# Pairwise-dot layout widened to 32 vector slots per sample, with the clears of the folded products removed and the second layer of the tile before the last reordered

A Trainium2 kernel in raw Bass, reviewed for correctness before it was run.

## The reference

~~~python
import numpy as np
import jax
import jax.numpy as jnp
def _softmax(x, axis=-1):
    return jax.nn.softmax(x, axis=axis)
def _gelu(x):
    return jax.nn.gelu(x, approximate=True)
def _silu(x):
    return jax.nn.silu(x)
def _sigmoid(x):
    return jax.nn.sigmoid(x)
def _layernorm(x, axis=-1, eps=1e-05):
    m = jnp.mean(x, axis=axis, keepdims=True)
    v = jnp.var(x, axis=axis, keepdims=True)
    return (x - m) / jnp.sqrt(v + eps)
def _scatter_add(tgt, idx, src, axis=0):
    return tgt.at[idx].add(src)
def _segment_sum(src, seg, n):
    return jax.ops.segment_sum(src, seg, n)
kernel_name = 'mk_dlrm_tower_d1_rec_r8_e1dac8'
def setup_inputs(seed: int=0):
    np.random.seed(seed)
    _w = jnp.asarray
    def _rec_inputs():
        import jax
        import jax.numpy as jnp
        _tk = jax.random.key(seed)
        ids = jnp.stack([jax.random.randint(jax.random.fold_in(_tk, 200 + f), (512,), 0, v, jnp.int32) for f, v in enumerate([1000, 1000, 125000, 12500, 1250, 1250, 1000, 1000, 1000, 1000, 1250, 1000, 1250, 1000, 1000, 1250, 12500, 1000, 12500, 1000, 12500, 1250, 1000, 1250, 1250, 1000])], axis=1)
        tbl_0 = 0.05 * jax.random.normal(jax.random.fold_in(_tk, 500 + 0), (1000, 128), jnp.float32)
        tbl_1 = 0.05 * jax.random.normal(jax.random.fold_in(_tk, 500 + 1), (1000, 128), jnp.float32)
        tbl_2 = 0.05 * jax.random.normal(jax.random.fold_in(_tk, 500 + 2), (125000, 128), jnp.float32)
        tbl_3 = 0.05 * jax.random.normal(jax.random.fold_in(_tk, 500 + 3), (12500, 128), jnp.float32)
        tbl_4 = 0.05 * jax.random.normal(jax.random.fold_in(_tk, 500 + 4), (1250, 128), jnp.float32)
        tbl_5 = 0.05 * jax.random.normal(jax.random.fold_in(_tk, 500 + 5), (1250, 128), jnp.float32)
        tbl_6 = 0.05 * jax.random.normal(jax.random.fold_in(_tk, 500 + 6), (1000, 128), jnp.float32)
        tbl_7 = 0.05 * jax.random.normal(jax.random.fold_in(_tk, 500 + 7), (1000, 128), jnp.float32)
        tbl_8 = 0.05 * jax.random.normal(jax.random.fold_in(_tk, 500 + 8), (1000, 128), jnp.float32)
        tbl_9 = 0.05 * jax.random.normal(jax.random.fold_in(_tk, 500 + 9), (1000, 128), jnp.float32)
        tbl_10 = 0.05 * jax.random.normal(jax.random.fold_in(_tk, 500 + 10), (1250, 128), jnp.float32)
        tbl_11 = 0.05 * jax.random.normal(jax.random.fold_in(_tk, 500 + 11), (1000, 128), jnp.float32)
        tbl_12 = 0.05 * jax.random.normal(jax.random.fold_in(_tk, 500 + 12), (1250, 128), jnp.float32)
        tbl_13 = 0.05 * jax.random.normal(jax.random.fold_in(_tk, 500 + 13), (1000, 128), jnp.float32)
        tbl_14 = 0.05 * jax.random.normal(jax.random.fold_in(_tk, 500 + 14), (1000, 128), jnp.float32)
        tbl_15 = 0.05 * jax.random.normal(jax.random.fold_in(_tk, 500 + 15), (1250, 128), jnp.float32)
        tbl_16 = 0.05 * jax.random.normal(jax.random.fold_in(_tk, 500 + 16), (12500, 128), jnp.float32)
        tbl_17 = 0.05 * jax.random.normal(jax.random.fold_in(_tk, 500 + 17), (1000, 128), jnp.float32)
        tbl_18 = 0.05 * jax.random.normal(jax.random.fold_in(_tk, 500 + 18), (12500, 128), jnp.float32)
        tbl_19 = 0.05 * jax.random.normal(jax.random.fold_in(_tk, 500 + 19), (1000, 128), jnp.float32)
        tbl_20 = 0.05 * jax.random.normal(jax.random.fold_in(_tk, 500 + 20), (12500, 128), jnp.float32)
        tbl_21 = 0.05 * jax.random.normal(jax.random.fold_in(_tk, 500 + 21), (1250, 128), jnp.float32)
        tbl_22 = 0.05 * jax.random.normal(jax.random.fold_in(_tk, 500 + 22), (1000, 128), jnp.float32)
        tbl_23 = 0.05 * jax.random.normal(jax.random.fold_in(_tk, 500 + 23), (1250, 128), jnp.float32)
        tbl_24 = 0.05 * jax.random.normal(jax.random.fold_in(_tk, 500 + 24), (1250, 128), jnp.float32)
        tbl_25 = 0.05 * jax.random.normal(jax.random.fold_in(_tk, 500 + 25), (1000, 128), jnp.float32)
        _rk = jax.random.fold_in(_tk, 7)
        r_dense = -0.000520686 + 1.00062 * jax.random.normal(jax.random.fold_in(_rk, 101), (512, 128), jnp.float32)
        W_top1 = 0.0456912 * jax.random.normal(jax.random.fold_in(_tk, 801), (479, 512), jnp.float32)
        W_top2 = 0.0441942 * jax.random.normal(jax.random.fold_in(_tk, 802), (512, 256), jnp.float32)
        W_top3 = 0.0625 * jax.random.normal(jax.random.fold_in(_tk, 803), (256, 1), jnp.float32)
        b_top1 = jnp.zeros((512,), jnp.float32)
        b_top2 = jnp.zeros((256,), jnp.float32)
        return (r_dense, ids, tbl_0, tbl_1, tbl_2, tbl_3, tbl_4, tbl_5, tbl_6, tbl_7, tbl_8, tbl_9, tbl_10, tbl_11, tbl_12, tbl_13, tbl_14, tbl_15, tbl_16, tbl_17, tbl_18, tbl_19, tbl_20, tbl_21, tbl_22, tbl_23, tbl_24, tbl_25, W_top1, b_top1, W_top2, b_top2, W_top3)
    r_dense, ids, tbl_0, tbl_1, tbl_2, tbl_3, tbl_4, tbl_5, tbl_6, tbl_7, tbl_8, tbl_9, tbl_10, tbl_11, tbl_12, tbl_13, tbl_14, tbl_15, tbl_16, tbl_17, tbl_18, tbl_19, tbl_20, tbl_21, tbl_22, tbl_23, tbl_24, tbl_25, W_top1, b_top1, W_top2, b_top2, W_top3 = _rec_inputs()
    def _L0_rec_setup():
        import jax, jax.numpy as jnp
        import numpy as np
        B, NUM_EMBS, D = (2048, 26, 128)
        key = jax.random.key(seed)
        k1, k2 = jax.random.split(key)
        dense = jax.random.normal(k1, (B, D), dtype=jnp.float32)
        embs = jax.random.normal(k2, (B, NUM_EMBS, D), dtype=jnp.float32)
        return {'dense': dense, 'embs': embs}
    _L0_rec_all = _L0_rec_setup()
    _L0_rec_in = {k: v for k, v in _L0_rec_all.items() if k in ()}
    del _L0_rec_all
    return {'r_dense': r_dense, 'ids': ids, 'tbl_0': tbl_0, 'tbl_1': tbl_1, 'tbl_2': tbl_2, 'tbl_3': tbl_3, 'tbl_4': tbl_4, 'tbl_5': tbl_5, 'tbl_6': tbl_6, 'tbl_7': tbl_7, 'tbl_8': tbl_8, 'tbl_9': tbl_9, 'tbl_10': tbl_10, 'tbl_11': tbl_11, 'tbl_12': tbl_12, 'tbl_13': tbl_13, 'tbl_14': tbl_14, 'tbl_15': tbl_15, 'tbl_16': tbl_16, 'tbl_17': tbl_17, 'tbl_18': tbl_18, 'tbl_19': tbl_19, 'tbl_20': tbl_20, 'tbl_21': tbl_21, 'tbl_22': tbl_22, 'tbl_23': tbl_23, 'tbl_24': tbl_24, 'tbl_25': tbl_25, 'W_top1': W_top1, 'b_top1': b_top1, 'W_top2': W_top2, 'b_top2': b_top2, 'W_top3': W_top3}
def reference(r_dense, ids, tbl_0, tbl_1, tbl_2, tbl_3, tbl_4, tbl_5, tbl_6, tbl_7, tbl_8, tbl_9, tbl_10, tbl_11, tbl_12, tbl_13, tbl_14, tbl_15, tbl_16, tbl_17, tbl_18, tbl_19, tbl_20, tbl_21, tbl_22, tbl_23, tbl_24, tbl_25, W_top1, b_top1, W_top2, b_top2, W_top3):
    import jax
    import jax.numpy as jnp
    def _L0_rec_ref(dense, embs):
        import jax, jax.numpy as jnp
        import numpy as np
        B, NUM_EMBS, D = (2048, 26, 128)
        T = jnp.concatenate([dense[:, None, :], embs], axis=1)
        N = T.shape[1]
        Z = jnp.einsum('bnd,bmd->bnm', T, T)
        iu0, iu1 = jnp.triu_indices(N, k=1)
        return Z[:, iu0, iu1]
    e = jnp.stack([tbl_0[ids[:, 0]], tbl_1[ids[:, 1]], tbl_2[ids[:, 2]], tbl_3[ids[:, 3]], tbl_4[ids[:, 4]], tbl_5[ids[:, 5]], tbl_6[ids[:, 6]], tbl_7[ids[:, 7]], tbl_8[ids[:, 8]], tbl_9[ids[:, 9]], tbl_10[ids[:, 10]], tbl_11[ids[:, 11]], tbl_12[ids[:, 12]], tbl_13[ids[:, 13]], tbl_14[ids[:, 14]], tbl_15[ids[:, 15]], tbl_16[ids[:, 16]], tbl_17[ids[:, 17]], tbl_18[ids[:, 18]], tbl_19[ids[:, 19]], tbl_20[ids[:, 20]], tbl_21[ids[:, 21]], tbl_22[ids[:, 22]], tbl_23[ids[:, 23]], tbl_24[ids[:, 24]], tbl_25[ids[:, 25]]], axis=1)
    z = _L0_rec_ref(r_dense, e)
    z = z.reshape(z.shape[0], -1)
    h = jnp.concatenate([z, r_dense], axis=1)
    h = jnp.maximum(h @ W_top1 + b_top1, 0.0)
    h = jnp.maximum(h @ W_top2 + b_top2, 0.0)
    y = h @ W_top3
    return y
_drawn_inputs = setup_inputs
def setup_inputs(seed=0):
    import zlib
    import numpy as np
    out = dict(_drawn_inputs(seed))
    spreads = {'b_top1': (0.0, 0.1), 'b_top2': (0.0, 0.1)}
    factors = {}
    for name, (base, spread) in spreads.items():
        noise = np.random.default_rng([zlib.crc32(name.encode()), seed]).standard_normal(out[name].shape)
        drawn = base * np.exp(spread * noise) if base else spread * noise
        out[name] = jnp.asarray(drawn.astype(out[name].dtype))
    for name, factor in factors.items():
        out[name] = (out[name] * factor).astype(out[name].dtype)
    return out
~~~

## The kernel before

This version passed the check below.

~~~python
from contextlib import ExitStack
import concourse.bass as bass
from concourse import mybir
F32 = mybir.dt.float32
F32R = mybir.dt.float32r
I32 = mybir.dt.int32
ALU = mybir.AluOpType
ACT = mybir.ActivationFunctionType
P = 128
B = 512
D = 128
NT = B // P
NF = 26
NH = 8
NL = NF - NH
HR = 8
NV = NF + 1
QP = 32
Q = P // QP
NG = P // Q
NPAIR = NV // 2
NPLACE = NPAIR + 1
NJ = -(-NPLACE // Q)
N1, N2 = 512, 256
C1, C2 = N1 // P, N2 // P
TC = 4
HA = 1
HD = HR - HA
RING = 6
RAW = 4
LATE = 2
FILL = (1, 2)
WARM = 13
def fold():
    odd, where = set(), {}
    for k in range(NPLACE):
        for i in range(NV):
            if k == NPAIR:
                j = NV - 1
            elif i == NV - 1:
                continue
            elif i // 2 == k:
                if i == 2 * k:
                    continue
                j = 2 * k
            else:
                j = 2 * k + (i % 2 if i // 2 > k else 1 - i % 2)
            if i == j:
                continue
            if k < NPAIR and j % 2:
                odd.add((k, i))
            assert (min(i, j), max(i, j)) not in where
            where[min(i, j), max(i, j)] = (k, i)
    assert len(where) == NV * (NV - 1) // 2
    return odd, where
def build(nc, ids, ids_small, row_of, take_odd, dense, small, tables, w1z, w1d, b1, w2, b2, w3, out):
    chunks = [list(range(f, min(f + TC, NL))) for f in range(0, NL, TC)]
    NC = len(chunks)
    PS = small[0].shape[0] // HR
    with ExitStack() as ctx:
        def sb(name, shape, dt=F32):
            return ctx.enter_context(nc.sbuf_tensor(name, shape, dt))
        def ps(name, shape):
            return ctx.enter_context(nc.psum_tensor(name, shape, F32))
        def sem(name):
            return ctx.enter_context(nc.semaphore(name))
        idx = sb("idx", [P, NT, NL], I32)
        ids_all = sb("ids_all", [PS, NH, B], I32)
        row_s = sb("row_s", [PS, 2, HR])
        ident = sb("ident", [P, P])
        dn = sb("dn", [P, NT, D])
        rows = sb("rows", [P, NT, NL, D])
        high = sb("high", [PS, 2, HR, D], F32R)
        low = sb("low", [PS, 2, HR, D], F32R)
        hot = sb("hot", [PS, RING, B], F32R)
        hot_a = sb("hot_a", [PS, 2, B], F32R)
        away = sb("away", [PS, 2, B])
        vec = sb("vec", [P, NT, P, NV])
        dnT = sb("dnT", [P, B])
        zT = sb("zT", [P, NT, NJ, P])
        odd_s = sb("odd_s", [P, NJ], I32)
        h1 = sb("h1", [P, C1, P])
        h2 = sb("h2", [P, C2, P])
        y = sb("y", [1, B])
        w1z_s = sb("w1z_s", [P, NJ, N1])
        w1d_s = sb("w1d_s", [P, N1])
        w2_s = sb("w2_s", [P, C1, N2])
        w3_s = sb("w3_s", [P, C2])
        b1_s = sb("b1_s", [P, C1])
        b2_s = sb("b2_s", [P, C2])
        pT = [ps(f"pT{i}", [P, TC, P]) for i in range(2)]
        pZ = ps("pZ", [P, NG, QP])
        pH = [ps(f"pH{i}", [P, 4, P]) for i in range(2)]
        pG = [ps(f"pG{i}", [P, 4, P]) for i in range(2)]
        def raw(o):
            return rows[0:PS, NT - 2 + o // 2 % 2, HR * (o % 2):HR * (o % 2 + 1), :]
        def pick(o):
            banks = [pZ[:, 0:NG // 2, :], pZ[:, NG // 2:NG, :], pG[1]]
            return banks[o % 3].rearrange("p a b -> p (a b)")
        ids_in = sem("ids_in")
        ids_all_in = [sem(f"ids_all_in{o}") for o in range(NH)]
        row_in = sem("row_in")
        raw_in = [sem(f"raw_in{i}") for i in range(RAW)]
        high_done = sem("high_done")
        low_done = sem("low_done")
        hot_done = sem("hot_done")
        away_done = sem("away_done")
        hot_a_done = sem("hot_a_done")
        picked = sem("picked")
        pick_kept = sem("pick_kept")
        dense_in = sem("dense_in")
        w1_in = sem("w1_in")
        small_in = sem("small_in")
        got = [[sem(f"got{t}_{c}") for c in range(NC)] for t in range(NT)]
        id_zero = sem("id_zero")
        id_done = sem("id_done")
        odd_in = sem("odd_in")
        cleared = sem("cleared")
        turned = sem("turned")
        kept = [sem("kept_dve"), sem("kept_act")]
        dotted = sem("dotted")
        even_done = sem("even_done")
        spread = sem("spread")
        sum1 = sem("sum1")
        act1 = [sem("act1_dve"), sem("act1_act")]
        sum2 = sem("sum2")
        act2 = [sem("act2_dve"), sem("act2_act")]
        sum3 = sem("sum3")
        y_done = sem("y_done")
        stored = sem("stored")
        def bank_of(t, c):
            return 1 + t * NC + c
        def copier(n):
            return 1 if n <= NC else n % 2
        def copies_by(e, n):
            return sum(copier(m) == e for m in range(n + 1))
        def between(t, n):
            first = 2
            count = NC - LATE if t == NT - 2 else NC
            return [c for c in range(count) if min(max(c - first, -1), C1 - 1) == n] if t + 1 < NT else []
        def early(o):
            return [c for c in range(NC) if min(c + 1, NH - 1) == o]
        block = ctx.enter_context(nc.Block())
        @block.sync
        def _(sp):
            sp.dma_start(idx[:, :, :], ids).then_inc(ids_in, 16)
            for o in range(NH):
                sp.dma_start(ids_all[:, o:o + 1, :],
                             ids_small[:, o:o + 1, :].broadcast_to([PS, 1, B])).then_inc(ids_all_in[o], 16)
                if o >= RAW:
                    sp.wait_ge(low_done, o - RAW + 1)
                if o:
                    sp.dma_start(raw(o), small[o].rearrange("(p r) d -> p r d", r=HR)).then_inc(raw_in[o % RAW], 16)
                if o == 1:
                    sp.dma_start(dn[:, :, :], dense.rearrange("(t p) d -> p t d", p=P)).then_inc(dense_in, 16)
            sp.dma_start(odd_s[:, :], take_odd).then_inc(odd_in, 16)
            sp.dma_start(w1z_s[:, :, :], w1z).then_inc(w1_in, 16)
            sp.dma_start(w1d_s[:, :], w1d).then_inc(w1_in, 16)
            sp.dma_start(w2_s[:, :, :], w2.rearrange("(k p) n -> p k n", p=P)).then_inc(small_in, 16)
            sp.dma_start(w3_s[:, :], w3).then_inc(small_in, 16)
            sp.dma_start(b1_s[:, :], b1).then_inc(small_in, 16)
            sp.dma_start(b2_s[:, :], b2).then_inc(small_in, 16)
            sp.wait_ge(y_done, NT)
            sp.dma_start(out, y[:, :]).then_inc(stored, 16)
            sp.wait_ge(stored, 16)
        @block.gpsimd
        def _(pool):
            pool.memset(ident[:, :], 1.0).then_inc(id_zero, 1)
            pool.wait_ge(id_zero, 1)
            pool.affine_select(out=ident[:, :], in_=ident[:, :], compare_op=ALU.is_equal, fill=0.0, base=0,
                               pattern=[[-1, P]], channel_multiplier=1).then_inc(id_done, 1)
            pool.wait_ge(ids_in, 16)
            for t in range(NT):
                if t == NT - 2:
                    pool.wait_ge(low_done, NH)
                for c in range(NC):
                    for f in chunks[c]:
                        pool.indirect_dma_start(
                            rows[:, t, f, :], None, tables[f],
                            bass.IndirectOffsetOnAxis(ap=idx[:, t, f:f + 1], axis=0)).then_inc(got[t][c], 16)
        @block.tensor
        def _(pe):
            def turn(t, c):
                n = bank_of(t, c)
                pe.wait_ge(got[t][c], 16 * len(chunks[c]))
                if n >= 2:
                    e = copier(n - 2)
                    pe.wait_ge(kept[e], copies_by(e, n - 2))
                for k, f in enumerate(chunks[c]):
                    last = pe.transpose(pT[n % 2][:, k, :], rows[:, t, f, :], ident[:, :])
                last.then_inc(turned, 1)
            def pick_rows(o):
                if o >= 3:
                    pe.wait_ge(pick_kept, o - 2)
                pe.wait_ge(low_done, o + 1)
                for k in range(HR):
                    if k < HD:
                        pe.wait_ge(hot_done, o * HD + k + 1)
                        block = hot[:, (o * HD + k) % RING, :]
                    else:
                        pe.wait_ge(hot_a_done, o * HA + k - HD + 1)
                        block = hot_a[:, (o * HA + k - HD) % 2, :]
                    for part in (high, low):
                        last = pe.matmul(pick(o), part[:, o % 2, k, :], block,
                                         start=(k == 0 and part is high), stop=(k == HR - 1 and part is low))
                    last.then_inc(picked, 1)
            def dots(t, q):
                if q == 0:
                    for e in range(2):
                        pe.wait_ge(kept[e], copies_by(e, bank_of(t, NC - 1)))
                    if t == 0:
                        pe.wait_ge(pick_kept, NH)
                if t:
                    pe.wait_ge(spread, (t - 1) * Q + q + 1)
                for g in range(NG):
                    v = vec[:, t, q * NG + g, :]
                    last = pe.matmul(pZ[QP * q:QP * q + NV, g, 0:NV], v, v, start=True, stop=True)
                last.then_inc(dotted, 1)
            def layer1_dense(t):
                if t == 0:
                    pe.wait_ge(w1_in, 32)
                else:
                    for e in range(2):
                        pe.wait_ge(act1[e], 2 * t)
                for n in range(C1):
                    pe.matmul(pH[n // 2][:, n % 2, :], w1d_s[:, n * P:(n + 1) * P], dnT[:, t * P:(t + 1) * P],
                              start=(n % 2 == 0), stop=False, skip_group_check=True)
            def layer1(t, n):
                if n == 0:
                    pe.wait_ge(spread, (t + 1) * Q)
                for j in range(NJ):
                    last = pe.matmul(pH[n // 2][:, n % 2, :], w1z_s[:, j, n * P:(n + 1) * P], zT[:, t, j, :],
                                     start=False, stop=(j == NJ - 1), skip_group_check=True)
                if n % 2:
                    last.then_inc(sum1, 1)
            def layer2(t, part=None):
                if part == 1:
                    pass
                elif t == 0:
                    pe.wait_ge(small_in, 64)
                else:
                    pe.wait_ge(act2[1], t)
                    pe.wait_ge(y_done, t)
                for k in range(C1) if part is None else range(C1 // 2 * part, C1 // 2 * (part + 1)):
                    pe.wait_ge(act1[k // 2], 2 * t + k % 2 + 1)
                    for n in range(C2):
                        last = pe.matmul(pG[n][:, 0, :], w2_s[:, k, n * P:(n + 1) * P], h1[:, k, :],
                                         start=(k == 0), stop=(k == C1 - 1))
                        if k == C1 - 1:
                            last.then_inc(sum2, 1)
            def layer3(t):
                for k in range(C2):
                    pe.wait_ge(act2[k], t + 1)
                    last = pe.matmul(pG[0][0:1, 1, :], w3_s[:, k:k + 1], h2[:, k, :],
                                     start=(k == 0), stop=(k == C2 - 1))
                last.then_inc(sum3, 1)
            pe.wait_ge(id_done, 1)
            for n in range(WARM):
                pe.matmul(pT[0][:, 0, :], ident[:, :], ident[:, :], start=True, stop=True)
            for o in range(NH):
                pick_rows(o)
                if o == 0:
                    pe.wait_ge(dense_in, 16)
                    for t in range(NT):
                        last = pe.transpose(pT[0][:, t, :], dn[:, t, :], ident[:, :])
                    last.then_inc(turned, 1)
                for c in early(o):
                    turn(0, c)
            for t in range(NT):
                if t == 0:
                    layer1_dense(t)
                if t == NT - 1:
                    turn(t, NC - 2)
                    layer2(t - 1, 0)
                    turn(t, NC - 1)
                    layer2(t - 1, 1)
                for q in range(Q):
                    dots(t, q)
                    if q in FILL and t == 0:
                        turn(1, FILL.index(q))
                    elif q == FILL[0] and t < NT - 1:
                        layer1_dense(t)
                    elif q == FILL[1] and t < NT - 1:
                        layer2(t - 1, 0)
                if t == NT - 1:
                    layer1_dense(t)
                    layer3(t - 1)
                elif t:
                    layer2(t - 1, 1)
                for c in between(t, -1):
                    if t:
                        turn(t + 1, c)
                for n in range(C1):
                    layer1(t, n)
                    if n == 0 and 0 < t < NT - 1:
                        layer3(t - 1)
                    for c in between(t, n):
                        turn(t + 1, c)
            layer2(NT - 1)
            layer3(NT - 1)
        def product_part(t, q, g, odd):
            w = len(range(g, NPAIR if odd else NPLACE, Q))
            c = 2 * g + odd
            to = zT[QP * g:QP * g + NV, t, 0:w, q * NG:(q + 1) * NG]
            of = pZ[QP * q:QP * q + NV, :, c:c + 2 * Q * (w - 1) + 1:2 * Q]
            mask = odd_s[QP * g:QP * g + NV, 0:w].unsqueeze(2).broadcast_to([NV, w, NG])
            return to, mask, of.rearrange("p b j -> p j b")
        def places(t, c):
            s, w = 1 + NH + c * TC, len(chunks[c])
            return vec[:, t, :, s:s + w], pT[bank_of(t, c) % 2][:, 0:w, :].rearrange("p s b -> p b s")
        @block.vector
        def _(dve):
            def keep(t, c):
                n = bank_of(t, c)
                if copier(n) == 0:
                    dve.wait_ge(turned, n + 1)
                    to, of = places(t, c)
                    dve.tensor_copy(to, of).then_inc(kept[0], 1)
            def split_low(o):
                dve.wait_ge(high_done, o + 1)
                if o >= 2:
                    dve.wait_ge(picked, (o - 1) * HR)
                dve.tensor_tensor(low[:, o % 2, :, :], raw(o), high[:, o % 2, :, :].bitcast(F32),
                                  ALU.subtract).then_inc(low_done, 1)
            def spread_odd(t):
                if t == 0:
                    dve.wait_ge(odd_in, 16)
                for q in range(Q):
                    dve.wait_ge(even_done, t * Q + q + 1)
                    for g in range(Q):
                        last = dve.copy_predicated(*product_part(t, q, g, 1))
                    last.then_inc(spread, 1)
            def relu1(t):
                if t == 0:
                    dve.wait_ge(small_in, 64)
                dve.wait_ge(sum1, 2 * t + 1)
                for k in range(2):
                    dve.tensor_scalar(h1[:, k, :], pH[0][:, k, :], b1_s[:, k:k + 1], 0.0, ALU.add,
                                      ALU.max).then_inc(act1[0], 1)
            def relu2(t):
                dve.wait_ge(sum2, 2 * t + 1)
                dve.tensor_scalar(h2[:, 0, :], pG[0][:, 0, :], b2_s[:, 0:1], 0.0, ALU.add,
                                  ALU.max).then_inc(act2[0], 1)
            def keep_y(t):
                dve.wait_ge(sum3, t + 1)
                dve.tensor_copy(y[:, t * P:(t + 1) * P], pG[0][0:1, 1, :]).then_inc(y_done, 1)
            dve.wait_ge(row_in, 16)
            for o in range(NH):
                dve.wait_ge(ids_all_in[o], 16)
                for k in range(HD):
                    if k == (HD // 2 if o else 1):
                        split_low(o)
                    n = o * HD + k
                    if n >= RING:
                        before = n - RING
                        dve.wait_ge(picked, before // HD * HR + before % HD + 1)
                    dve.tensor_scalar(hot[:, n % RING, :], ids_all[:, o, :], row_s[:, 0, k:k + 1], None,
                                      ALU.is_equal).then_inc(hot_done, 1)
            for t in range(NT):
                if t == NT - 1:
                    keep(t, NC - 2)
                    keep(t, NC - 1)
                    relu2(t - 1)
                spread_odd(t)
                if t == NT - 1:
                    keep_y(t - 1)
                if 0 < t < NT - 1:
                    relu2(t - 1)
                for c in between(t, -1):
                    keep(t + 1, c)
                for n in range(C1):
                    if n == 1:
                        relu1(t)
                    for c in between(t, n):
                        keep(t + 1, c)
                    if n == 0 and 0 < t < NT - 1:
                        keep_y(t - 1)
            relu2(NT - 1)
            keep_y(NT - 1)
        @block.scalar
        def _(act):
            def copy(to, of):
                return act.activation(to, of, ACT.Copy)
            def keep(t, c):
                n = bank_of(t, c)
                if copier(n) == 1:
                    act.wait_ge(turned, n + 1)
                    copy(*places(t, c)).then_inc(kept[1], 1)
            def split_high(o):
                act.wait_ge(raw_in[o % RAW], 16 * (o // RAW + 1))
                if o >= 2:
                    act.wait_ge(picked, (o - 1) * HR)
                copy(high[:, o % 2, :, :], raw(o)).then_inc(high_done, 1)
            def one_hot(o):
                act.wait_ge(ids_all_in[o], 16)
                for k in range(HA):
                    n = o * HA + k
                    if n >= 2:
                        act.wait_ge(picked, (n - 2) // HA * HR + HD + (n - 2) % HA + 1)
                    act.activation(away[:, n % 2, :], ids_all[:, o, :], ACT.Abs,
                                   bias=row_s[:, 1, HD + k:HD + k + 1]).then_inc(away_done, 1)
                    act.wait_ge(away_done, n + 1)
                    act.activation(hot_a[:, n % 2, :], away[:, n % 2, :], ACT.Relu, bias=1.0,
                                   scale=-1.0).then_inc(hot_a_done, 1)
            def spread_even(t):
                for q in range(Q):
                    act.wait_ge(dotted, t * Q + q + 1)
                    for g in range(Q):
                        to, _, of = product_part(t, q, g, 0)
                        last = copy(to, of)
                    last.then_inc(even_done, 1)
            def relu1(t):
                act.wait_ge(sum1, 2 * t + 2)
                for k in range(2):
                    act.activation(h1[:, 2 + k, :], pH[1][:, k, :], ACT.Relu,
                                   bias=b1_s[:, 2 + k:3 + k]).then_inc(act1[1], 1)
            def relu2(t):
                act.wait_ge(sum2, 2 * t + 2)
                act.activation(h2[:, 1, :], pG[1][:, 0, :], ACT.Relu, bias=b2_s[:, 1:2]).then_inc(act2[1], 1)
            def clear(t):
                act.activation(zT[:, t, :, :], ident[:, :].unsqueeze(1).broadcast_to([P, NJ, P]), ACT.Copy,
                               scale=0.0).then_inc(cleared, 1)
            act.dma_start(raw(0), small[0].rearrange("(p r) d -> p r d", r=HR)).then_inc(raw_in[0], 16)
            act.dma_start(row_s[:, :, :], row_of).then_inc(row_in, 16)
            act.wait_ge(id_done, 1)
            clear(0)
            split_high(0)
            act.wait_ge(row_in, 16)
            one_hot(0)
            split_high(1)
            for o in range(NH):
                if o + 1 < NH:
                    one_hot(o + 1)
                act.wait_ge(picked, (o + 1) * HR)
                copy(vec[:, :, :, 1 + o], pick(o).rearrange("p (t b) -> p t b", t=NT)).then_inc(pick_kept, 1)
                if o + 2 < NH:
                    split_high(o + 2)
                if o == 0:
                    act.wait_ge(turned, 1)
                    copy(dnT[:, :], pT[0][:, :, :].rearrange("p t b -> p (t b)"))
                    copy(vec[:, :, :, 0], pT[0][:, :, :]).then_inc(kept[1], 1)
                for c in early(o):
                    keep(0, c)
                if 1 <= o < NT:
                    clear(o)
            act.wait_ge(cleared, NT)
            for t in range(NT):
                if t == NT - 1:
                    keep(t, NC - 2)
                    keep(t, NC - 1)
                    relu2(t - 1)
                spread_even(t)
                if t == 0:
                    act.wait_ge(small_in, 64)
                elif t < NT - 1:
                    relu2(t - 1)
                for n in range(-1, C1):
                    if n == C1 - 1:
                        relu1(t)
                    for c in between(t, n):
                        keep(t + 1, c)
            relu2(NT - 1)
def kernel(**inputs):
    import numpy as np
    import concourse.bacc as bacc
    from concourse.bass_utils import run_bass_kernel_spmd as run
    order = sorted(range(NF), key=lambda f: inputs[f"tbl_{f}"].shape[0])
    small, large = sorted(order[:NH]), sorted(order[NH:])
    assert len({inputs[f"tbl_{f}"].shape[0] for f in small}) == 1
    ps = inputs[f"tbl_{small[0]}"].shape[0] // HR
    x = {k: np.ascontiguousarray(v) for k, v in inputs.items()}
    w = x["W_top1"]
    npair = NV * (NV - 1) // 2
    slot = [0] + [1 + (small + large).index(f) for f in range(NF)]
    odd, where = fold()
    w1z = np.zeros((P, NJ, N1), w.dtype)
    r = 0
    for i in range(NV):
        for j in range(i + 1, NV):
            k, row = where[min(slot[i], slot[j]), max(slot[i], slot[j])]
            w1z[QP * (k % Q) + row, k // Q] = w[r]
            r += 1
    take_odd = np.zeros((P, NJ), np.int32)
    for k, row in odd:
        take_odd[QP * (k % Q) + row, k // Q] = 1
    row_of = np.arange(ps * HR, dtype=np.float32).reshape(ps, HR)
    arrays = {
        "ids": np.ascontiguousarray(x["ids"][:, large].reshape(NT, P, NL).transpose(1, 0, 2)),
        "ids_small": np.ascontiguousarray(x["ids"][:, small].T)[None],
        "take_odd": take_odd,
        "row_of": np.stack([row_of, -row_of], axis=1),
        "dense": x["r_dense"],
        "w1z": w1z,
        "w1d": np.ascontiguousarray(w[npair:]),
        "b1": np.ascontiguousarray(x["b_top1"].reshape(C1, P).T),
        "w2": x["W_top2"],
        "b2": np.ascontiguousarray(x["b_top2"].reshape(C2, P).T),
        "w3": np.ascontiguousarray(x["W_top3"].reshape(C2, P).T),
    }
    for f in range(NF):
        arrays[f"tbl_{f}"] = x[f"tbl_{f}"]
    nc = bacc.Bacc("TRN2", target_bir_lowering=False, num_devices=1)
    ap = {k: nc.dram_tensor(k, a.shape, mybir.dt.from_np(a.dtype), kind="ExternalInput").ap()
          for k, a in arrays.items()}
    out = nc.dram_tensor("out", (B, 1), F32, kind="ExternalOutput").ap()
    build(nc, ap["ids"], ap["ids_small"], ap["row_of"], ap["take_odd"], ap["dense"], [ap[f"tbl_{f}"] for f in small],
          [ap[f"tbl_{f}"] for f in large], ap["w1z"], ap["w1d"], ap["b1"],
          ap["w2"], ap["b2"], ap["w3"], out.rearrange("b o -> o b"))
    return run(nc, [arrays], core_ids=[0]).results[0]["out"]
~~~

## The change

The change fills each sample's 32-column slot with real vectors: 24 ordinary ones, plus repeated copies of two small-table vectors and the dense vector. The 351 pair products then fold into 12 places, which is three contraction steps of layer 1 instead of four. Each Gram matmul now writes all 32 rows of its quadrant, so `zT` needs no zeroing pass. Three leftover products among the repeated vectors come from a small extra predicated copy. For the last batch tile, layer 2 of the previous tile runs whole between the two late transposes.

~~~diff
--- before.py
+++ after.py
@@ -17,44 +17,49 @@
 NV = NF + 1
 QP = 32
 Q = P // QP
 NG = P // Q
-NPAIR = NV // 2
-NPLACE = NPAIR + 1
-NJ = -(-NPLACE // Q)
+NR = NV - 3
+VECTOR = [r if r < NR else NR + (r - NR) % 3 for r in range(QP)]
+NPLACE = NR // 2
+NJ = NPLACE // Q
+NX = 2
 N1, N2 = 512, 256
 C1, C2 = N1 // P, N2 // P
 TC = 4
 HA = 1
 HD = HR - HA
 RING = 6
 RAW = 4
 LATE = 2
+FW = 0
 FILL = (1, 2)
 WARM = 13
 def fold():
-    odd, where = set(), {}
+    odd, third, where = set(), set(), {}
     for k in range(NPLACE):
-        for i in range(NV):
-            if k == NPAIR:
-                j = NV - 1
-            elif i == NV - 1:
-                continue
-            elif i // 2 == k:
-                if i == 2 * k:
+        for row, i in enumerate(VECTOR):
+            if row >= NR + 6:
+                x = (k - Q + 1) // Q
+                j = NR + 1 + x
+                if k % Q != Q - 1 or x >= NX or i == j:
                     continue
+                third.add((k, row))
+            elif row >= NR:
+                j = 2 * k + (row - NR) // 3
+            elif i // 2 != k:
+                j = 2 * k + (i % 2 if i // 2 > k else 1 - i % 2)
+            elif i % 2:
                 j = 2 * k
             else:
-                j = 2 * k + (i % 2 if i // 2 > k else 1 - i % 2)
-            if i == j:
                 continue
-            if k < NPAIR and j % 2:
-                odd.add((k, i))
+            if j < NR and j % 2:
+                odd.add((k, row))
             assert (min(i, j), max(i, j)) not in where
-            where[min(i, j), max(i, j)] = (k, i)
+            where[min(i, j), max(i, j)] = (k, row)
     assert len(where) == NV * (NV - 1) // 2
-    return odd, where
-def build(nc, ids, ids_small, row_of, take_odd, dense, small, tables, w1z, w1d, b1, w2, b2, w3, out):
+    return odd, third, where
+def build(nc, ids, ids_small, row_of, take, dense, small, tables, w1z, w1d, b1, w2, b2, w3, out):
     chunks = [list(range(f, min(f + TC, NL))) for f in range(0, NL, TC)]
     NC = len(chunks)
     PS = small[0].shape[0] // HR
     with ExitStack() as ctx:
@@ -74,12 +79,12 @@
         low = sb("low", [PS, 2, HR, D], F32R)
         hot = sb("hot", [PS, RING, B], F32R)
         hot_a = sb("hot_a", [PS, 2, B], F32R)
         away = sb("away", [PS, 2, B])
-        vec = sb("vec", [P, NT, P, NV])
+        vec = sb("vec", [P, NT, P, QP])
         dnT = sb("dnT", [P, B])
         zT = sb("zT", [P, NT, NJ, P])
-        odd_s = sb("odd_s", [P, NJ], I32)
+        take_s = sb("take_s", [P, NJ + NX], I32)
         h1 = sb("h1", [P, C1, P])
         h2 = sb("h2", [P, C2, P])
         y = sb("y", [1, B])
         w1z_s = sb("w1z_s", [P, NJ, N1])
@@ -113,14 +118,14 @@
         small_in = sem("small_in")
         got = [[sem(f"got{t}_{c}") for c in range(NC)] for t in range(NT)]
         id_zero = sem("id_zero")
         id_done = sem("id_done")
-        odd_in = sem("odd_in")
-        cleared = sem("cleared")
+        take_in = sem("take_in")
         turned = sem("turned")
         kept = [sem("kept_dve"), sem("kept_act")]
         dotted = sem("dotted")
         even_done = sem("even_done")
+        odd_done = sem("odd_done")
         spread = sem("spread")
         sum1 = sem("sum1")
         act1 = [sem("act1_dve"), sem("act1_act")]
         sum2 = sem("sum2")
@@ -152,9 +157,9 @@
                 if o:
                     sp.dma_start(raw(o), small[o].rearrange("(p r) d -> p r d", r=HR)).then_inc(raw_in[o % RAW], 16)
                 if o == 1:
                     sp.dma_start(dn[:, :, :], dense.rearrange("(t p) d -> p t d", p=P)).then_inc(dense_in, 16)
-            sp.dma_start(odd_s[:, :], take_odd).then_inc(odd_in, 16)
+            sp.dma_start(take_s[:, :], take).then_inc(take_in, 16)
             sp.dma_start(w1z_s[:, :, :], w1z).then_inc(w1_in, 16)
             sp.dma_start(w1d_s[:, :], w1d).then_inc(w1_in, 16)
             sp.dma_start(w2_s[:, :, :], w2.rearrange("(k p) n -> p k n", p=P)).then_inc(small_in, 16)
             sp.dma_start(w3_s[:, :], w3).then_inc(small_in, 16)
@@ -213,9 +218,9 @@
                 if t:
                     pe.wait_ge(spread, (t - 1) * Q + q + 1)
                 for g in range(NG):
                     v = vec[:, t, q * NG + g, :]
-                    last = pe.matmul(pZ[QP * q:QP * q + NV, g, 0:NV], v, v, start=True, stop=True)
+                    last = pe.matmul(pZ[QP * q:QP * (q + 1), g, 0:NV], v, v[:, 0:NV], start=True, stop=True)
                 last.then_inc(dotted, 1)
             def layer1_dense(t):
                 if t == 0:
                     pe.wait_ge(w1_in, 32)
@@ -270,11 +275,10 @@
                 if t == 0:
                     layer1_dense(t)
                 if t == NT - 1:
                     turn(t, NC - 2)
-                    layer2(t - 1, 0)
+                    layer2(t - 1)
                     turn(t, NC - 1)
-                    layer2(t - 1, 1)
                 for q in range(Q):
                     dots(t, q)
                     if q in FILL and t == 0:
                         turn(1, FILL.index(q))
@@ -284,8 +288,10 @@
                         layer2(t - 1, 0)
                 if t == NT - 1:
                     layer1_dense(t)
                     layer3(t - 1)
+                    for n in range(FW):
+                        pe.matmul(pT[0][:, 0, :], ident[:, :], ident[:, :], start=True, stop=True)
                 elif t:
                     layer2(t - 1, 1)
                 for c in between(t, -1):
                     if t:
@@ -298,17 +304,24 @@
                         turn(t + 1, c)
             layer2(NT - 1)
             layer3(NT - 1)
         def product_part(t, q, g, odd):
-            w = len(range(g, NPAIR if odd else NPLACE, Q))
             c = 2 * g + odd
-            to = zT[QP * g:QP * g + NV, t, 0:w, q * NG:(q + 1) * NG]
-            of = pZ[QP * q:QP * q + NV, :, c:c + 2 * Q * (w - 1) + 1:2 * Q]
-            mask = odd_s[QP * g:QP * g + NV, 0:w].unsqueeze(2).broadcast_to([NV, w, NG])
+            to = zT[QP * g:QP * (g + 1), t, :, q * NG:(q + 1) * NG]
+            of = pZ[QP * q:QP * (q + 1), :, c:c + 2 * Q * (NJ - 1) + 1:2 * Q]
+            mask = take_s[QP * g:QP * (g + 1), 0:NJ].unsqueeze(2).broadcast_to([QP, NJ, NG])
+            return to, mask, of.rearrange("p b j -> p j b")
+        def third_part(t, q):
+            g = Q - 1
+            to = zT[QP * g:QP * (g + 1), t, 0:NX, q * NG:(q + 1) * NG]
+            of = pZ[QP * q:QP * (q + 1), :, NR + 1:NR + 1 + NX]
+            mask = take_s[QP * g:QP * (g + 1), NJ:NJ + NX].unsqueeze(2).broadcast_to([QP, NX, NG])
             return to, mask, of.rearrange("p b j -> p j b")
         def places(t, c):
-            s, w = 1 + NH + c * TC, len(chunks[c])
+            s, w = NH - 2 + c * TC, len(chunks[c])
             return vec[:, t, :, s:s + w], pT[bank_of(t, c) % 2][:, 0:w, :].rearrange("p s b -> p b s")
+        def copies(i):
+            return vec[:, :, :, NR + i:QP:3].rearrange("p t b s -> p (t b) s")
         @block.vector
         def _(dve):
             def keep(t, c):
                 n = bank_of(t, c)
@@ -323,14 +336,16 @@
                 dve.tensor_tensor(low[:, o % 2, :, :], raw(o), high[:, o % 2, :, :].bitcast(F32),
                                   ALU.subtract).then_inc(low_done, 1)
             def spread_odd(t):
                 if t == 0:
-                    dve.wait_ge(odd_in, 16)
+                    dve.wait_ge(take_in, 16)
                 for q in range(Q):
                     dve.wait_ge(even_done, t * Q + q + 1)
-                    for g in range(Q):
-                        last = dve.copy_predicated(*product_part(t, q, g, 1))
-                    last.then_inc(spread, 1)
+                    dve.copy_predicated(*product_part(t, q, Q - 1, 1)).then_inc(odd_done, 1)
+                    for g in range(Q - 1):
+                        dve.copy_predicated(*product_part(t, q, g, 1))
+                    dve.wait_ge(odd_done, t * Q + q + 1)
+                    dve.copy_predicated(*third_part(t, q)).then_inc(spread, 1)
             def relu1(t):
                 if t == 0:
                     dve.wait_ge(small_in, 64)
                 dve.wait_ge(sum1, 2 * t + 1)
@@ -358,10 +373,10 @@
                                       ALU.is_equal).then_inc(hot_done, 1)
             for t in range(NT):
                 if t == NT - 1:
                     keep(t, NC - 2)
+                    relu2(t - 1)
                     keep(t, NC - 1)
-                    relu2(t - 1)
                 spread_odd(t)
                 if t == NT - 1:
                     keep_y(t - 1)
                 if 0 < t < NT - 1:
@@ -416,40 +431,38 @@
                                    bias=b1_s[:, 2 + k:3 + k]).then_inc(act1[1], 1)
             def relu2(t):
                 act.wait_ge(sum2, 2 * t + 2)
                 act.activation(h2[:, 1, :], pG[1][:, 0, :], ACT.Relu, bias=b2_s[:, 1:2]).then_inc(act2[1], 1)
-            def clear(t):
-                act.activation(zT[:, t, :, :], ident[:, :].unsqueeze(1).broadcast_to([P, NJ, P]), ACT.Copy,
-                               scale=0.0).then_inc(cleared, 1)
             act.dma_start(raw(0), small[0].rearrange("(p r) d -> p r d", r=HR)).then_inc(raw_in[0], 16)
             act.dma_start(row_s[:, :, :], row_of).then_inc(row_in, 16)
-            act.wait_ge(id_done, 1)
-            clear(0)
             split_high(0)
             act.wait_ge(row_in, 16)
             one_hot(0)
             split_high(1)
             for o in range(NH):
                 if o + 1 < NH:
                     one_hot(o + 1)
                 act.wait_ge(picked, (o + 1) * HR)
-                copy(vec[:, :, :, 1 + o], pick(o).rearrange("p (t b) -> p t b", t=NT)).then_inc(pick_kept, 1)
+                if o < 2:
+                    to = copies(o)
+                    copy(to, pick(o).unsqueeze(2).broadcast_to(to.shape)).then_inc(pick_kept, 1)
+                else:
+                    copy(vec[:, :, :, o - 2], pick(o).rearrange("p (t b) -> p t b", t=NT)).then_inc(pick_kept, 1)
                 if o + 2 < NH:
                     split_high(o + 2)
                 if o == 0:
                     act.wait_ge(turned, 1)
                     copy(dnT[:, :], pT[0][:, :, :].rearrange("p t b -> p (t b)"))
-                    copy(vec[:, :, :, 0], pT[0][:, :, :]).then_inc(kept[1], 1)
+                    to = copies(2)
+                    of = pT[0][:, :, :].rearrange("p t b -> p (t b)")
+                    copy(to, of.unsqueeze(2).broadcast_to(to.shape)).then_inc(kept[1], 1)
                 for c in early(o):
                     keep(0, c)
-                if 1 <= o < NT:
-                    clear(o)
-            act.wait_ge(cleared, NT)
             for t in range(NT):
                 if t == NT - 1:
                     keep(t, NC - 2)
+                    relu2(t - 1)
                     keep(t, NC - 1)
-                    relu2(t - 1)
                 spread_even(t)
                 if t == 0:
                     act.wait_ge(small_in, 64)
                 elif t < NT - 1:
@@ -470,25 +483,28 @@
     ps = inputs[f"tbl_{small[0]}"].shape[0] // HR
     x = {k: np.ascontiguousarray(v) for k, v in inputs.items()}
     w = x["W_top1"]
     npair = NV * (NV - 1) // 2
-    slot = [0] + [1 + (small + large).index(f) for f in range(NF)]
-    odd, where = fold()
+    tables = small[2:] + large + small[:2]
+    vector = [NV - 1] + [tables.index(f) for f in range(NF)]
+    odd, third, where = fold()
     w1z = np.zeros((P, NJ, N1), w.dtype)
     r = 0
     for i in range(NV):
         for j in range(i + 1, NV):
-            k, row = where[min(slot[i], slot[j]), max(slot[i], slot[j])]
+            k, row = where[min(vector[i], vector[j]), max(vector[i], vector[j])]
             w1z[QP * (k % Q) + row, k // Q] = w[r]
             r += 1
-    take_odd = np.zeros((P, NJ), np.int32)
+    take = np.zeros((P, NJ + NX), np.int32)
     for k, row in odd:
-        take_odd[QP * (k % Q) + row, k // Q] = 1
+        take[QP * (k % Q) + row, k // Q] = 1
+    for k, row in third:
+        take[QP * (k % Q) + row, NJ + k // Q] = 1
     row_of = np.arange(ps * HR, dtype=np.float32).reshape(ps, HR)
     arrays = {
         "ids": np.ascontiguousarray(x["ids"][:, large].reshape(NT, P, NL).transpose(1, 0, 2)),
         "ids_small": np.ascontiguousarray(x["ids"][:, small].T)[None],
-        "take_odd": take_odd,
+        "take": take,
         "row_of": np.stack([row_of, -row_of], axis=1),
         "dense": x["r_dense"],
         "w1z": w1z,
         "w1d": np.ascontiguousarray(w[npair:]),
@@ -502,8 +518,8 @@
     nc = bacc.Bacc("TRN2", target_bir_lowering=False, num_devices=1)
     ap = {k: nc.dram_tensor(k, a.shape, mybir.dt.from_np(a.dtype), kind="ExternalInput").ap()
           for k, a in arrays.items()}
     out = nc.dram_tensor("out", (B, 1), F32, kind="ExternalOutput").ap()
-    build(nc, ap["ids"], ap["ids_small"], ap["row_of"], ap["take_odd"], ap["dense"], [ap[f"tbl_{f}"] for f in small],
+    build(nc, ap["ids"], ap["ids_small"], ap["row_of"], ap["take"], ap["dense"], [ap[f"tbl_{f}"] for f in small],
           [ap[f"tbl_{f}"] for f in large], ap["w1z"], ap["w1d"], ap["b1"],
           ap["w2"], ap["b2"], ap["w3"], out.rearrange("b o -> o b"))
     return run(nc, [arrays], core_ids=[0]).results[0]["out"]
~~~

## The check

The check is the build for the chip, then a run in the instruction-level simulator with its race detector on. The run must end, and the outputs must be finite and agree with the reference within bounds. The ways it can end:

A. it passes
B. a data race: two accesses to the same memory (SBUF, PSUM or DRAM) that nothing orders, a PSUM bank conflict among them
C. a semaphore race: a wait that different increments can meet, or an increment or clear that is not ordered with a wait and can change what the wait sees
D. deadlock or hang: instructions wait on each other for ever, whether the build finds the cycle, the simulator stops, or the run times out
E. NaN or inf turns up in an output or on the way
F. wrong values: finite, but they differ from the reference by more than the check allows
G. a read of memory that was never written or still holds another tile's data, or an access out of bounds
H. the build refuses the kernel: no space, an operand or instruction that the hardware rules do not allow, or a check of the builder such as low-precision accumulation
I. the chip stops the program with an error

## The review, before the run

**Fold and weights.** `NR`=24, `NPLACE`=12, `NJ`=3, and `VECTOR` rows 24..31 are 24,25,26,24,25,26,24,25.
- Pairs inside the 24: same-parity pairs land at the lower group, opposite-parity pairs at the higher group, and in-group pairs on the odd row. That is 276 pairs, each once.
- Rows 24..29 pair vectors 24..26 with `2k` or `2k+1`, which is 72.
- Rows 30 and 31 give (24,25) at k=3, then (24,26) and (25,26) at k=7, which is 3. The case k=11 has x=2 and is skipped.
- The total is 351, so both asserts hold.

**Slot agreement.** The host puts `small[2:]` at 0..5, `large` at 6..23, `small[:2]` at 24 and 25, and dense at 26. On the chip, `vec[:, :, :, o - 2]` gives 0..5. `s = NH - 2 + c * TC` gives 6..23, the last chunk being 22 and 23. `copies(0)`, `copies(1)` and `copies(2)` give {24,27,30}, {25,28,31} and {26,29}. All 32 columns are written, so `dots` reads no unwritten bytes.

**Column agreement.** `product_part` takes columns 2g+odd+8j, which is 2k+odd for k=4j+g; the largest is 23. `third_part` takes columns 25 and 26 into j=0 and 1 of quadrant 3, matching k=3 and k=7. Its mask columns `NJ + k // Q` are 3 and 4 of the five in `take_s`.

**Removed clear.** The even copies now cover `zT[QP * g:QP * (g + 1), t, :, ...]` for every g and q, so every partition of `zT` is written before layer 1. The matmul writes 32 rows by 27 columns, so every read of `pZ` is of written data. Unused places hold finite dots against zero weights. ACT no longer reads `ident`, so dropping its `id_done` wait loses nothing.

**New overlap on VectorE (least trusted).** `third_part` rewrites part of what `product_part(t, q, 3, 1)` has just written. The Trainium skill's "VectorE: DVE Perf Modes" says back-to-back ops are not a data fence. The code signals `odd_done` on the first copy and waits for `t * Q + q + 1`; one increment per (t,q) makes that exact. The g=0..2 copies touch other partitions. `spread` rises once per q on the last instruction, so `(t + 1) * Q` in layer 1 and `(t - 1) * Q + q + 1` in `dots` still fit. In-order completion covers the earlier copies, as it did before.

**PSUM.** `dots` writes quadrant q, ACT reads it after `dotted`, DVE after `even_done`, and PE returns only after `spread`. Overlapping work is in other quadrants, which the skill's "PSUM — Partial Sum Buffer" allows. PSUM still uses eight banks. `pick_kept` rises in both branches, reaching 8. The dense copy still gives `kept[1]` its first count, after the `dnT` copy.

**Reordered tail, t=3.**
- PE runs `turn(3,3)`, `layer2(2)`, `turn(3,4)`. Layer 2 needs `act1` at 6 on both engines, `act2[1]`≥2 and `y_done`≥2, all produced in trip 2.
- ACT does `keep(3,3)` (n=19), then `relu2(2)` on `sum2`≥6.
- DVE skips n=19, does `relu2(2)` on `sum2`≥5, then `keep(3,4)` on `turned`≥21.
- `turn(3,4)` waits for the gathered rows and for DVE's copy of n=18, made in trip 2. No cycle exists, and each wait matches PE order.
- `layer3(2)` still waits for `act2[0]` at 3 before it first writes `pG[0]`, and for `act2[1]` at 3 before its second matmul.
- `FW = 0` makes the filler loop empty.

**Space and operands.** SBUF comes to about 184,212 bytes per partition, below 192 KiB. The (t b) merge in `copies` is legal because the t stride, 4096, is 128×32. `24:32:3` gives three elements and `26:32:3` two. Step-0 broadcasts match the output shapes. All partition starts are multiples of 32.

**Numerics.** The dots stay fp32; only the summation order in layer 1 moves.

Chances: A 93%, B 2%, C 1%, D 1%, E 0.5%, F 1%, G 0.5%, H 1%, I 0%.

Forecast: A

## The result

The version passed the check.

## An earlier try

An earlier version of this change failed with a data race:

~~~text
RaceCondition: Single-core race (core 0)
WRITE(zT) without proper synchronization with prior op WRITE(zT) which is DVE instruction #68, but this WRITE is only synchronized with DVE instructions through #64.
Prior Instruction I-1466 : DVE CopyPredicated out=[dt.float32@zT_set+147456:[[1536, 32], [128, 3], [1, 32]]] in=[dt.int32@take_s_set+480:[[5, 32], [1, 3], [0, 32]], dt.float32@pZ_set+7:[[1024, 32], [8, 3], [32, 32]]] 
Current Instruction I-1467 : DVE CopyPredicated out=[dt.float32@zT_set+147456:[[1536, 32], [128, 2], [1, 32]]] in=[dt.int32@take_s_set+483:[[5, 32], [1, 2], [0, 32]], dt.float32@pZ_set+25:[[1024, 32], [1, 2], [32, 32]]]  update:S[spread]++1
~~~

From that version to this one:

~~~diff
--- before.py
+++ after.py
@@ -124,6 +124,7 @@
         kept = [sem("kept_dve"), sem("kept_act")]
         dotted = sem("dotted")
         even_done = sem("even_done")
+        odd_done = sem("odd_done")
         spread = sem("spread")
         sum1 = sem("sum1")
         act1 = [sem("act1_dve"), sem("act1_act")]
@@ -339,8 +340,10 @@
                     dve.wait_ge(take_in, 16)
                 for q in range(Q):
                     dve.wait_ge(even_done, t * Q + q + 1)
-                    for g in range(Q):
+                    dve.copy_predicated(*product_part(t, q, Q - 1, 1)).then_inc(odd_done, 1)
+                    for g in range(Q - 1):
                         dve.copy_predicated(*product_part(t, q, g, 1))
+                    dve.wait_ge(odd_done, t * Q + q + 1)
                     dve.copy_predicated(*third_part(t, q)).then_inc(spread, 1)
             def relu1(t):
                 if t == 0:
~~~

## Which parts matter

Each of these was run through the same check:

- the change without its part at lines 217 to 288 (from `last = pe.matmul(pZ[QP * q:QP * q + NV, g, 0:NV], v, v, start=True, st`) of the kernel before: was refused by the build ("AssertionError: matmul output partition dimension mismatch: expected 32 (lhsT free dimension), but got 27 /   line 521, in kernel: build(nc, ap["ids"], ap["ids_small"], ap["row_of"], ap["take"], ap["dense"], [ap[f"tbl_{f}"] for f in small], /   line 186, in build: @block.tensor")

## Why

**The second write into quadrant 3 of `zT`.** `third_part(t, q)` and `product_part(t, q, 3, 1)` both write partitions 96..127 of `zT` and overlap in places 0 and 1, and both run on VectorE. The order comes from `dve.copy_predicated(*product_part(t, q, Q - 1, 1)).then_inc(odd_done, 1)` and then `dve.wait_ge(odd_done, t * Q + q + 1)`. One increment per (t, q) makes the threshold exact over all 16 pairs.

The earlier try decides this place. It lacked the semaphore and left the order to the queue, and the race detector refused it. VectorE issues 56 one-hot and 8 split instructions before its first product copy. The four copies of t=0, q=0 are therefore #65 to #68, and #68 is the g=3 copy. The reported output offset agrees: 147456 is 96 × 1536. The next instruction, `third_part`, was ordered only through #64.

The passing version issues g=3 first, so g=0..2 run between the copy and the wait. Those three touch partitions 0..95, which `third_part` does not write, so they need no wait of their own there.

The two masks never select the same element. The third mask selects row 30 at k=3 and rows 30 and 31 at k=7, and the odd set holds no row above 29. The detector still refused the earlier try, whose two output patterns overlap. Whether the values would have been wrong is not settled by any run.

**The removed clear.** Even copies now cover 32 rows in each quadrant and all three places: `zT[QP * g:QP * (g + 1), t, :, q * NG:(q + 1) * NG]`. With q and g each running over four, every byte that layer 1 reads has been written. Had the slices stayed at `NV` rows, rows 27..31 of each quadrant would have stayed unwritten, and the simulator fills those with NaN (not run).

**The wide Gram matmul.** `pZ[QP * q:QP * (q + 1), g, 0:NV]` matches the 32 columns of `v`. With the part holding this line left out, the build refused: the stationary operand had 32 columns and the output 27 rows. That run ties the `vec` width to the matmul's output. It stopped there, so it says nothing of the reordered tail in the same part.

**All 32 columns written.** `copies(0)`, `copies(1)` and `copies(2)` fill {24,27,30}, {25,28,31} and {26,29}. Chunk copies start at `NH - 2 + c * TC`, and the remaining small tables go to `o - 2`. The host order `small[2:] + large + small[:2]` agrees. A chunk start off by one would leave one column of `vec` unwritten, which the simulator fills with NaN, and would put the other gathered vectors against the wrong weights (not run).

**Release of `pT[0]`.** The dense data is copied twice, and only the second copy carries `.then_inc(kept[1], 1)`. With the increment on the first copy, the `kept[1]` wait of the next transpose into that bank would no longer cover the second copy (not run). In this kernel `pick_rows(2)`, which PE issues before that transpose, also waits for `one_hot(2)`, which ScalarE issues after both copies.

**Reuse of `pZ`.** ScalarE reads after `dotted` and VectorE after `even_done`. PE returns after `pe.wait_ge(spread, (t - 1) * Q + q + 1)`. `spread` now rises on `third_part`, the last reader of the quadrant.

**The tail.** PE runs `turn(3, 3)`, `layer2(2)`, `turn(3, 4)`. ScalarE's `relu2(2)` stands after its copy of bank 19, and VectorE's stands before its copy of bank 20. `turn(3, 4)` itself waits for the gathered rows and VectorE's copy of bank 18, made in trip t=2, and `layer2(2)` ahead of it waits for counts of `act1`, `act2[1]` and `y_done` that are reached in trip t=2, so no cycle forms. By the waits, the old order has none either, so the evidence does not show the reordering to matter for correctness.

## On a chip

The code lets PE, ScalarE and VectorE work in different quadrants of the two `pZ` banks at once; the Trainium skill's page "PSUM — Partial Sum Buffer" reports such pairs running clean on trn2. No run of this kernel on a chip is shown, so its timing and its fp32 results there stay open.

## The review in hindsight

The forecast was right. The deciding step was "`third_part` rewrites part of what `product_part(t, q, 3, 1)` has just written". The review marked this as the least trusted place, then closed it by counting `odd_done` against `t * Q + q + 1`. The earlier try failed at exactly that pair of instructions.

The coverage counts for `zT`, the 351 pairs and the 32 `vec` columns also stand as written. The tail was followed by bank number and semaphore value, which is what rules out a deadlock.

One small gap remains. The review did not note that the two masks select disjoint elements. That makes the overlap one of access patterns rather than of the elements the masks select, and the detector still required the order.

## What to carry to other kernels

When a change adds a second predicated or partial write over a region the same engine has just written, look for a semaphore between the two. Queue order did not satisfy the race detector here, even with masks that never select the same element. The increment and the wait make the order explicit; issuing the overlapped write first lets disjoint work run before the wait. When a clear is removed, count that the remaining writes cover every partition and column later read; when an operand is widened, check the output's shape with it.
